# A change to a kernel

A Trainium2 kernel in Tile for eight cores. Each change is traced through the code before it is run; then its result is given, and at the end why.

## The inputs

From the reference program:

~~~python
kernel_name = 'mk_audio_tower_d1_tok_audfeat1024_r4_31e672'
~~~

The reference program's inputs, by name, type and shape, before any split over the cores:

~~~text
x: bfloat16 [32, 375, 80]
L0_tok_W1: bfloat16 [640, 256]
L0_tok_b1: bfloat16 [256]
L0_tok_W2: bfloat16 [256, 256]
L0_tok_b2: bfloat16 [256]
L0_tok_gamma: bfloat16 [256]
L0_tok_beta: bfloat16 [256]
L0_attn_kernel: bfloat16 [3, 16, 256, 64]
L0_attn_WO: bfloat16 [1, 1024, 256]
L0_ffn_shared_up: bfloat16 [1, 256, 1024]
L0_ffn_shared_down: bfloat16 [1, 1024, 256]
L0_ffn_routed_up: bfloat16 [8, 256, 1024]
L0_ffn_routed_down: bfloat16 [8, 1024, 256]
L0_ffn_router_w: bfloat16 [256, 8]
~~~

## The kernel

This version passes the check below. Parts that the changes do not touch are left out, as marked.

~~~python
from contextlib import ExitStack
import concourse.bass as bass
import concourse.tile as tile
from concourse import mybir
BF = mybir.dt.bfloat16
F32 = mybir.dt.float32
ACT = mybir.ActivationFunctionType
ALU = mybir.AluOpType
AX = mybir.AxisListType
B, S, H, D = 4, 93, 16, 64
T = B * S
NO = 11
NB = 8 + NO
POOL_COPIES = (0, 1, 2, 5, 8)
SCATTER_AT = {6: (0,), 7: (1,), 8: (2,), 9: (3,), 11: (4,), 13: (5,), 15: (6,), 17: (7,), 19: (8,)}
COPY_AT = {6: (3,), 7: (4,), 9: (6, 5), 11: (8,), 12: (7,), 13: (9,), 15: (10,)}
NS = NB * 64
F16 = mybir.dt.float16
I32 = mybir.dt.int32
TT = 124
EPS = 1e-5
GROUPS = [list(range(8))]
# ... lines 23 to 43 stand in the diff
    with (
# ... lines 45 to 79 stand in the diff
            ds.append(nc.sync.dma_start(out=rw[:], in_=ins["L0_ffn_router_w"].rearrange("(k p) e -> p k e", p=128)))
# ... lines 81 to 197 stand in the diff
            pq = pp.tile([128, T], F32, name="pq")
# ... lines 199 to 205 stand in the diff
            nc.scalar.activation(msq[:], pm[:], ACT.Square)
            nc.vector.tensor_tensor(rstd[:], pq[:], msq[:], ALU.subtract)
# ... lines 208 to 267 stand in the diff
                            for par in range(2):
                                rs = slice(par * 64, par * 64 + 64)
                                nc.tensor.matmul(ps[:, par, j * 93:j * 93 + 93], qk[rs, 0, q * 4 + j, bs], qk[rs, 1, q * 4 + j, bs],
                                                 start=True, stop=True)
                        nc.vector.tensor_reduce(mx[:], ps[:, :, 0:372].rearrange("p a (b c) -> p a b c", c=93), AX.X, ALU.max)
                        nc.vector.tensor_scalar(out=mx[:], in0=mx[:], scalar1=-1.0 / 65536, scalar2=None, op0=ALU.mult)
                        for par in range(2):
# ... lines 275 to 338 stand in the diff
            gs = ep.tile([128, 8, T], BF, name="gs")
            def shared_up(f):
                pu = pp.tile([128, 512], F32, name="pu", tag="u", bufs=2)
                for k in range(2):
                    nc.tensor.matmul(pu[:, 0:T], up0[:, k, f * 128:(f + 1) * 128], xTh[:, k, :], start=k == 0, stop=k == 1)
                nc.scalar.activation(gs[:, f, :], pu[:, 0:T], ACT.Gelu)
            for f in range(4):
                shared_up(f)
            ixf = ep.tile([124, 3, 2], F32, name="ixf")
            nc.vector.tensor_copy(ixf[:], ix[:, :, 0:2])
            oh = ep.tile([124, 3, 2, 8], F32, name="oh")
            nc.vector.tensor_tensor(oh[:], io8[0:124, :].unsqueeze(1).unsqueeze(1).broadcast_to([124, 3, 2, 8]),
                                    ixf[:].unsqueeze(3).broadcast_to([124, 3, 2, 8]), ALU.is_equal)
            mk = ep.tile([124, 3, 8], BF, name="mk")
            nc.vector.tensor_tensor(mk[:], oh[:, :, 0, :], oh[:, :, 1, :], ALU.add)
            pc = pp.tile([128, 8], F32, name="pc", tag="d", bufs=2)
            for t in range(3):
                nc.tensor.matmul(pc[:], ones[0:124, :], mk[:, t, :], start=t == 0, stop=t == 2)
            pq = pp.tile([124, 3, 8], F32, name="pq", tag="d", bufs=2)
            nc.tensor.matmul(pq[:], tri[0:124, 0:124], mk[:], start=True, stop=False)
            nc.tensor.matmul(pq[:, 1, :], ones[0:124, 0:124], mk[:, 0, :], start=False, stop=False)
            nc.tensor.matmul(pq[:, 2, :], ones[0:124, 0:124], mk[:, 0, :], start=False, stop=False)
            nc.tensor.matmul(pq[:, 2, :], ones[0:124, 0:124], mk[:, 1, :], start=False, stop=True)
            for f in range(4, 8):
                shared_up(f)
            cmp = ep.tile([128, 8, 5], F32, name="cmp")
            nc.vector.tensor_tensor(cmp[:], pc[:].unsqueeze(2).broadcast_to([128, 8, 5]),
                                    io64[:].unsqueeze(1).broadcast_to([128, 8, 5]), ALU.is_gt)
            nb = ep.tile([128, 8], F32, name="nb")
            nc.vector.tensor_reduce(nb[:], cmp[:], AX.X, ALU.add)
            en = ep.tile([128, 8], F32, name="en")
            nc.vector.tensor_tensor_scan(en[:], onesf[:].broadcast_to([128, 8]), nb[:], 0.0, ALU.mult, ALU.add)
            st = ep.tile([128, 8], F32, name="st")
            nc.vector.tensor_tensor(st[:], en[:], nb[:], ALU.subtract)
            nc.vector.tensor_tensor(st[:], st[:], io8[:], ALU.subtract)
            nc.vector.tensor_scalar(out=st[:], in0=st[:], scalar1=64.0, scalar2=448.0, op0=ALU.mult, op1=ALU.add)
            sb = ep.tile([124, 3, 8], F32, name="sb")
            nc.vector.scalar_tensor_tensor(out=sb[:], in0=pq[:], scalar=64.0,
                                           in1=st[0:124, :].unsqueeze(1).broadcast_to([124, 3, 8]), op0=ALU.is_ge, op1=ALU.mult)
            nc.vector.tensor_tensor(sb[:], sb[:], pq[:], ALU.add)
            nc.vector.scalar_tensor_tensor(out=sb[:], in0=io8[0:124, :].unsqueeze(1).broadcast_to([124, 3, 8]), scalar=64.0,
                                           in1=sb[:], op0=ALU.mult, op1=ALU.add)
            nc.vector.tensor_tensor(oh[:], oh[:], sb[:].unsqueeze(2).broadcast_to([124, 3, 2, 8]), ALU.mult)
            sl = ep.tile([124, 3, 2], F32, name="sl")
            nc.vector.tensor_reduce(sl[:], oh[:], AX.X, ALU.add)
            pa = [pp.tile([124, 256], F32, name=f"pa{t}", tag="o", bufs=3) for t in range(3)]
            for t in range(3):
                for f in range(8):
                    nc.tensor.matmul(pa[t][:], gs[:, f, t * TT:(t + 1) * TT], dn0[:, f, :], start=f == 0, stop=False)
            G = ep.tile([124, 3, NS], BF, name="G")
            xg = ep.tile([128, 2, NS], BF, name="xg")
            HALF = [(0, 512, 512), (512, 704, 352)]
            def one_hot(o, n):
                for t in range(3):
                    ga = ep.tile([124, 704], BF, name="ga", bufs=2)
                    gb = ep.tile([124, 704], BF, name="gb", bufs=2)
                    nc.vector.tensor_scalar(out=ga[:, 0:n], in0=iotaS[0:124, o:o + n], scalar1=sl[:, t, 0:1], scalar2=None, op0=ALU.is_equal)
                    nc.vector.tensor_scalar(out=gb[:, 0:n], in0=iotaS[0:124, o:o + n], scalar1=sl[:, t, 1:2], scalar2=None, op0=ALU.is_equal)
                    nc.vector.tensor_tensor(G[:, t, o:o + n], ga[:, 0:n], gb[:, 0:n], ALU.add)
            def gather(o, n, w):
                for oc in range(o, o + n, w):
                    for m in range(2):
                        pg = pp.tile([128, 512], F32, name="pg", tag="d", bufs=2)
                        for t in range(3):
                            nc.tensor.matmul(pg[:, 0:w], xfb[0:124, t, m * 128:(m + 1) * 128], G[:, t, oc:oc + w], start=t == 0, stop=t == 2)
                        (nc.vector.tensor_copy if m else nc.scalar.copy)(xg[:, m, oc:oc + w], pg[:, 0:w])
            one_hot(*HALF[0][0:2])
            ce = ep.tile([1, NO, 8], F32, name="ce")
            nc.vector.tensor_tensor(ce[:], iob[:].unsqueeze(2).broadcast_to([1, NO, 8]),
                                    en[0:1, :].unsqueeze(1).broadcast_to([1, NO, 8]), ALU.is_ge)
            be = ep.tile([1, NO], F32, name="be")
            nc.vector.tensor_reduce(be[:], ce[:], AX.X, ALU.add)
            bi = ep.tile([1, NO], I32, name="bi")
            nc.vector.tensor_scalar(out=bi[:], in0=be[:], scalar1=7.0, scalar2=None, op0=ALU.min)
            gather(*HALF[0])
            ex = ep.tile([124, 3, 8], F32, name="ex")
            dn_ = ep.tile([124, 3, 8], F32, name="dn_")
            sm = ep.tile([124, 3], F32, name="sm")
            gt = ep.tile([124, 3, 2], F32, name="gt")
            nc.vector.tensor_tensor(ex[:], m8[:], m8[:, :, 0:1].broadcast_to([124, 3, 8]), ALU.subtract)
            nc.scalar.activation(ex[:], ex[:], ACT.Tanh, scale=0.5)
            one_hot(*HALF[1][0:2])
            nc.vector.tensor_scalar(out=dn_[:], in0=ex[:], scalar1=-1.0, scalar2=1.0, op0=ALU.mult, op1=ALU.add)
            nc.vector.reciprocal(dn_[:], dn_[:])
            nc.vector.scalar_tensor_tensor(out=ex[:], in0=ex[:], scalar=1.0, in1=dn_[:], op0=ALU.add, op1=ALU.mult)
            nc.vector.tensor_reduce(sm[:], ex[:], AX.X, ALU.add)
            nc.vector.reciprocal(sm[:], sm[:])
            nc.vector.tensor_tensor(gt[:], ex[:, :, 0:2], sm[:].unsqueeze(2).broadcast_to([124, 3, 2]), ALU.mult)
            dl = ep.tile([124, 3, 2], F32, name="dl")
            ab2 = ep.tile([124, 3, 2], F32, name="ab2")
            nc.vector.tensor_tensor(dl[:, :, 0], sl[:, :, 1], sl[:, :, 0], ALU.subtract)
            nc.vector.tensor_tensor(dl[:, :, 1], gt[:, :, 1], gt[:, :, 0], ALU.subtract)
            nc.vector.reciprocal(dl[:, :, 0], dl[:, :, 0])
            nc.vector.tensor_tensor(ab2[:, :, 0], dl[:, :, 0], dl[:, :, 1], ALU.mult)
            nc.vector.tensor_tensor(ab2[:, :, 1], ab2[:, :, 0], sl[:, :, 0], ALU.mult)
            nc.vector.tensor_tensor(ab2[:, :, 1], gt[:, :, 0], ab2[:, :, 1], ALU.subtract)
            Gg = ep.tile([124, 3, NS], BF, name="Gg")
            def gate_lines(i):
                o, n, _ = HALF[i // 3]
                t = i % 3
                li = ep.tile([124, 704], BF, name="li", bufs=2)
                nc.scalar.activation(li[:, 0:n], iotaS[0:124, o:o + n], ACT.Identity, scale=ab2[:, t, 0:1], bias=ab2[:, t, 1:2])
                nc.vector.tensor_tensor(Gg[:, t, o:o + n], li[:, 0:n], G[:, t, o:o + n], ALU.mult)
            wbs = {}
            def copy_weights(o):
# ... lines 444 to 446 left out
                _, (ev,) = nc.values_load_multi_w_load_instructions(
                    bi[0:1, o:o + 1], engines=[et], min_val=0, max_val=7,
                    skip_runtime_bounds_check_because="the value was clamped to 7 and counts from 0")
                eng.tensor_copy(wc[:], wr[:, ev, :])
                wbs[o] = wc
            g1s, yTs = {}, {}
            def weights(b):
                return wr[:, b, :] if b < 8 else wbs[b - 8][:]
            def block_up(b):
                wb = weights(b)
                pu = pp.tile([128, 8, 64], F32, name="pub", tag="u", bufs=2)
# ... lines 458 to 463 left out
            def block_down(b):
                wb = weights(b)
                pd = pp.tile([128, 2, 64], F32, name="pd", tag="d", bufs=2)
                for m in range(2):
                    for f in range(8):
                        nc.tensor.matmul(pd[:, m, :], wb[:, 2048 + f * 256 + m * 128:2048 + f * 256 + (m + 1) * 128], g1s[b][:, f, :],
# ... lines 470 to 472 left out
                nc.vector.tensor_copy(yTs[b // 2][:, :, b % 2 * 64:b % 2 * 64 + 64], pd[:])
            def scatter(i):
                n = min(128, NS - i * 128)
                pt = pp.tile([128, 5, 128], BF, name="pt", tag="x", bufs=1)
                for t in range(3):
                    nc.tensor.transpose(pt[0:n, t, 0:TT], Gg[:, t, i * 128:i * 128 + n], ident[0:124, 0:124])
                for m in range(2):
                    nc.tensor.transpose(pt[0:n, 3 + m, :], yTs[i][:, m, 0:n], ident[:])
                ST = ep.tile([128, 3, TT], BF, name="ST", bufs=3)
                nc.scalar.copy(ST[0:n], pt[0:n, 0:3, 0:TT])
                y = ep.tile([128, 2, 128], BF, name="y", bufs=3)
                nc.vector.tensor_copy(y[0:n], pt[0:n, 3:5, :])
                return ST, y
            def combine(i, STy):
                ST, y = STy
                n = min(128, NS - i * 128)
# ... lines 489 to 493 left out
            for b in range(NB + 1):
# ... lines 495 to 500 left out
                for i in list(ys):
                    combine(i, ys.pop(i))
# ... lines 503 to 509 left out
            for i in (8, 9):
                combine(i, ys.pop(i))
            for t in range(3):
                nc.vector.tensor_tensor(ob[0:124, t, :], pa[t][:], acc[0:124, t, :], ALU.add)
            es2.close()
        allo = ep.tile([128, 8, 768], BF, name="allo")
        with tc.collective(replica_groups=GROUPS, shared_outs=[allo[:]], sems=1) as cc:
            (recv,) = cc.sems
            inc = cc.remote_dma_broadcast_einops(allo[:], ob[:].rearrange("p a b -> p (a b)"), remote_sem=recv, repeat="R p f -> S p R f")
            cc.wait_inc(recv, inc, acquire=[allo[:]])
# ... lines 520 to 523 left out
~~~

## The check

Each version is built for the chip and then run in the instruction-level simulator with its race detector on. The run must end, and the outputs must be finite and agree with the reference within bounds. A version can fail by a data race, a semaphore race, a deadlock, NaN or inf, wrong values, a read of memory that it has not written, or a refusal by the build. The simulator fills memory that was never written with NaN and refuses most reads of bytes that still belong to an earlier tile. Tile gives a tile its slot at its first write; tiles of one tag take their slots in the order in which the code first writes them, while other ready work may be reordered; a deadlock over slots is found when the kernel is built.

## Change 1, to the kernel above

~~~diff
--- before.py
+++ after.py
@@ -23,21 +23,8 @@
 def input_shard_spec():
     return {"x": (("core_a", "core_b", "hbm"), None, None)}
 LIMIT = 40.0
-def attn_pv(nc, tc, sp, pp, pT, v, ones, attnT, b, q, bs):
-    po = pp.tile([128, 4, 93], F32, name="po", tag="A", bufs=4)
-    pd = pp.tile([128, 4, 93], F32, name="pd", tag="A", bufs=4)
-    for par in range(2):
-        ps_ = slice(par * 64, par * 64 + 64)
-        nc.tensor.matmul(pd[ps_, :, :], ones[0:93, 0:64], pT[:, par, q * 4:q * 4 + 4, :], start=True, stop=True)
-    for j in range(4):
-        for par in range(2):
-            ps_ = slice(par * 64, par * 64 + 64)
-            hh = (q * 4 + j) * 2 + par
-            nc.tensor.matmul(po[ps_, j, :], v[:, b, hh * 64:hh * 64 + 64], pT[:, par, q * 4 + j, :], start=True, stop=True)
-    rc = sp.tile([128, 4, 93], F32, name="rc", bufs=2)
-    nc.scalar.activation(rc[:], pd[:], ACT.Ln)
-    nc.scalar.activation(rc[:], rc[:], ACT.Exp, scale=-1.0)
-    nc.vector.tensor_tensor(attnT[:, q * 4:q * 4 + 4, bs], po[:], rc[:], ALU.mult)
+def sync_dep(tc, inst, on, kind=mybir.DependencyClass.Sync):
+    tc.add_manual_dep(inst.ins, on.ins.name, mybir.DependencyInfo(kind, mybir.DependencyReason.DATA), reason="order")
 def kernel(tc, ins, outs):
     nc = tc.nc
     out = outs[0]
@@ -45,35 +32,33 @@
         tc.sbuf_pool(name="w", bufs=1) as wp,
         tc.sbuf_pool(name="s", bufs=1) as sp,
     ):
-        nc.scalar.preload_act_table_set("natural_log_exp_and_others")
-        x = ins["x"]
         es = ExitStack()
         ep = es.enter_context(tc.sbuf_pool(name="e", bufs=1))
+        x = ins["x"]
         xs = ep.tile([94, B, 320], BF, name="xs")
         nc.vector.memset(xs[64:94, :, 240:320], 0.0)
         nc.sync.dma_start(out=xs[0:93, :, :], in_=x[:, 0:372, :].rearrange("b (j f) d -> j b (f d)", f=4))
-        nc.sync.dma_start(out=xs[93:94, :, 0:240], in_=x[:, 372:375, :].rearrange("b f d -> b (f d)").unsqueeze(0))
         CH = [(0, 107), (107, 107), (214, 106)]
         w1 = ep.tile([107, 3, 2, 256], BF, name="w1")
         W1 = ins["L0_tok_W1"].rearrange("(h r) n -> r h n", h=2)
+        vec = ep.tile([4, 256], BF, name="vec")
+        w2 = ep.tile([128, 2, 256], BF, name="w2")
         for c, (o, n) in enumerate(CH):
-            nc.scalar.dma_start(out=w1[0:n, c, :, :], in_=W1[o:o + n])
-        vec = sp.tile([8, 128], BF, name="vec")
+            nc.sync.dma_start(out=w1[0:n, c, :, :], in_=W1[o:o + n])
+        nc.scalar.dma_start(out=xs[93:94, :, 0:240], in_=x[:, 372:375, :].rearrange("b f d -> b (f d)").unsqueeze(0))
         for i, nm in enumerate(["L0_tok_b1", "L0_tok_b2", "L0_tok_gamma", "L0_tok_beta"]):
-            nc.gpsimd.dma_start(out=vec[2 * i:2 * i + 2, :], in_=ins[nm].rearrange("(a p) -> a p", p=128))
-        w2 = ep.tile([128, 2, 256], BF, name="w2")
+            nc.scalar.dma_start(out=vec[i:i + 1, :], in_=ins[nm].rearrange("(a p) -> a p", a=1))
         nc.scalar.dma_start(out=w2[:], in_=ins["L0_tok_W2"].rearrange("(k p) n -> p k n", p=128))
-        wqkv = ep.tile([128, 3, 2, 1024], BF, name="wqkv")
-        for i in range(3):
-            for k in range(2):
-                nc.sync.dma_start(
-                    out=wqkv[:, i, k, :].rearrange("p (h d) -> p h d", d=64),
-                    in_=ins["L0_attn_kernel"][i, :, k * 128:(k + 1) * 128, :].rearrange("h p d -> p h d"))
+        nc.scalar.preload_act_table_set("natural_log_exp_and_others")
+        wqkv = ep.tile([128, 3, 16, 2, 64], BF, name="wqkv")
         wo = wp.tile([128, 8, 256], BF, name="wo")
         rw = wp.tile([128, 2, 8], BF, name="rw")
         up0 = wp.tile([128, 2, 1024], BF, name="up0")
         dn0 = wp.tile([128, 8, 256], BF, name="dn0")
         wr = wp.tile([128, 8, 4096], BF, name="wr")
+        for i in range(3):
+            nc.sync.dma_start(out=wqkv[:, i].rearrange("p h k d -> p h (k d)"),
+                              in_=ins["L0_attn_kernel"][i].rearrange("h (p k) d -> p h (k d)", k=2))
         def late_loads(after):
             wov = ins["L0_attn_WO"][0].rearrange("(d p two) m -> two d p m", two=2, p=8)
             ds = [nc.sync.dma_start(out=wo[t * 64:(t + 1) * 64, :, :], in_=wov[t]) for t in range(2)]
@@ -81,117 +66,141 @@
             for e in range(9):
                 us = ins["L0_ffn_shared_up"][0] if e == 0 else ins["L0_ffn_routed_up"][e - 1]
                 dd = ins["L0_ffn_shared_down"][0] if e == 0 else ins["L0_ffn_routed_down"][e - 1]
-                ds.append(nc.sync.dma_start(out=up0[:] if e == 0 else wr[:, e - 1, 0:2048].rearrange("p (k f) -> p k f", k=2), in_=us.rearrange("(k p) f -> p k f", p=128)))
-                ds.append(nc.sync.dma_start(out=dn0[:] if e == 0 else wr[:, e - 1, 2048:4096].rearrange("p (k m) -> p k m", k=8), in_=dd.rearrange("(k p) m -> p k m", p=128)))
+                ds.append(nc.sync.dma_start(out=up0[:] if e == 0 else wr[:, e - 1, 0:2048].rearrange("p (k f) -> p k f", k=2),
+                                            in_=us.rearrange("(k p) f -> p k f", p=128)))
+                ds.append(nc.sync.dma_start(out=dn0[:] if e == 0 else wr[:, e - 1, 2048:4096].rearrange("p (k m) -> p k m", k=8),
+                                            in_=dd.rearrange("(k p) m -> p k m", p=128)))
             for d in ds:
-                tc.add_manual_dep(d.ins, after.ins.name,
-                                  mybir.DependencyInfo(mybir.DependencyClass.Sync, mybir.DependencyReason.DATA), reason="late")
+                sync_dep(tc, d, after)
         identf = wp.tile([128, 128], F32, name="identf")
         nc.gpsimd.memset(identf[:], 0.0)
         nc.gpsimd.affine_select(out=identf[:], in_=identf[:], compare_op=ALU.not_equal, fill=1.0, base=0,
                                 pattern=[[-1, 128]], channel_multiplier=1)
         ident = wp.tile([128, 128], BF, name="ident")
         nc.vector.tensor_copy(ident[:], identf[:])
+        ones = wp.tile([128, 128], BF, name="ones")
+        nc.vector.memset(ones[:], 1.0)
         onesm = wp.tile([128, 128], BF, name="onesm")
         nc.vector.memset(onesm[:], 1.0 / 256)
-        ones = wp.tile([128, 128], BF, name="ones")
-        nc.vector.memset(ones[:], 1.0)
         onesf = wp.tile([128, 1], F32, name="onesf")
         nc.vector.memset(onesf[:], 1.0)
-        avg4 = wp.tile([4, 4], F32, name="avg4")
-        nc.vector.tensor_scalar(out=avg4[:], in0=identf[0:4, 0:4], scalar1=0.125, scalar2=None, op0=ALU.mult)
         mhalf = wp.tile([128, 2], F32, name="mhalf")
         nc.vector.memset(mhalf[:], -0.5)
         epsc = wp.tile([128, 1], F32, name="epsc")
         nc.vector.memset(epsc[:], EPS)
+        seli = wp.tile([32, 4], I32, name="seli")
+        nc.gpsimd.iota(seli[:], [[-1, 4]], base=4, channel_multiplier=1)
+        sel = wp.tile([32, 4], F32, name="sel")
+        nc.vector.tensor_scalar(out=seli[:], in0=seli[:], scalar1=3, scalar2=None, op0=ALU.bitwise_and)
+        nc.vector.tensor_scalar(out=sel[:], in0=seli[:], scalar1=0.0, scalar2=0.125, op0=ALU.is_equal, op1=ALU.mult)
         iotaS = wp.tile([128, NS], F16, name="iotaS")
-        nc.gpsimd.iota(iotaS[:], [[1, NS]], base=0, channel_multiplier=0, allow_small_or_imprecise_dtypes=True)
         io8 = wp.tile([128, 8], F32, name="io8")
-        nc.gpsimd.iota(io8[:], [[1, 8]], base=0, channel_multiplier=0, allow_small_or_imprecise_dtypes=True)
         io64 = wp.tile([128, 5], F32, name="io64")
-        nc.gpsimd.iota(io64[:], [[64, 5]], base=64, channel_multiplier=0, allow_small_or_imprecise_dtypes=True)
         iob = wp.tile([1, NO], F32, name="iob")
-        nc.gpsimd.iota(iob[:], [[1, NO]], base=0, channel_multiplier=0, allow_small_or_imprecise_dtypes=True)
         tri = wp.tile([128, 128], BF, name="tri")
-        nc.gpsimd.memset(tri[:], 1.0)
-        nc.gpsimd.affine_select(out=tri[:], in_=tri[:], compare_op=ALU.is_gt, fill=0.0, base=0,
-                                pattern=[[1, 128]], channel_multiplier=-1)
+        v = ep.tile([93, B, 16, 65], BF, name="v")
+        def more_constants():
+            nc.gpsimd.memset(v[:, :, :, 64:65], 1.0)
+            nc.gpsimd.iota(iotaS[:], [[1, NS]], base=0, channel_multiplier=0, allow_small_or_imprecise_dtypes=True)
+            nc.gpsimd.iota(io8[:], [[1, 8]], base=0, channel_multiplier=0, allow_small_or_imprecise_dtypes=True)
+            nc.gpsimd.iota(io64[:], [[64, 5]], base=64, channel_multiplier=0, allow_small_or_imprecise_dtypes=True)
+            nc.gpsimd.iota(iob[:], [[1, NO]], base=0, channel_multiplier=0, allow_small_or_imprecise_dtypes=True)
+            nc.gpsimd.memset(tri[:], 1.0)
+            nc.gpsimd.affine_select(out=tri[:], in_=tri[:], compare_op=ALU.is_gt, fill=0.0, base=0,
+                                    pattern=[[1, 128]], channel_multiplier=-1)
+        more_constants()
+        wsq = ep.tile([128, 2], F32, name="wsq")
+        junk = ep.tile([128, 2048], BF, name="junk")
         xT = ep.tile([107, 3, B, 94], BF, name="xT")
         hT = ep.tile([128, 2, T], F32, name="hT")
         hhi = sp.tile([128, 2, T], BF, name="hhi")
         hlo = sp.tile([128, 2, T], BF, name="hlo")
+        xn = ep.tile([128, 2, T], BF, name="xn")
         with tc.psum_pool(name="p1", bufs=1) as pp:
-            pv = pp.tile([128, 8], BF, name="pv", tag="sm")
-            nc.tensor.transpose(pv[:], vec[:], ident[0:8, 0:8])
-            vecT = sp.tile([128, 8], F32, name="vecT")
-            nc.vector.tensor_copy(vecT[:], pv[:])
+            pwm = pp.tile([128, 128], F32, name="pwm")
+            def warm(n, after=None):
+                for _ in range(n):
+                    mm = nc.tensor.matmul(pwm[:], ones[:], ones[:], start=True, stop=True)
+                    if after is not None:
+                        sync_dep(tc, mm, after)
+            warm(34)
             for c, (o, n) in enumerate(CH):
                 pt = pp.tile([107, B, 94], BF, name="pt", bufs=2)
                 for b in range(B):
                     nc.tensor.transpose(pt[0:n, b, :], xs[:, b, o:o + n], ident[0:94, 0:94])
                 (nc.vector.tensor_copy if c != 1 else nc.scalar.copy)(xT[0:n, c, :, :], pt[0:n, :, :])
+            pv = pp.tile([128, 4, 4], BF, name="pv", tag="sm")
+            for m in range(2):
+                nc.tensor.transpose(pv[:, m, :], vec[:, m * 128:(m + 1) * 128], ident[0:4, 0:4])
+                nc.tensor.transpose(pv[:, 2 + m, :], vec[:, m:256:2], ident[0:4, 0:4])
+            vecT = sp.tile([128, 4, 4], F32, name="vecT")
+            nc.vector.tensor_copy(vecT[:], pv[:])
             h1f = ep.tile([128, 2, T], F32, name="h1f")
             h1h = ep.tile([128, 2, T], BF, name="h1h")
             h1l = ep.tile([128, 2, T], BF, name="h1l")
             for m in range(2):
                 ph = pp.tile([128, T], F32, name="ph", bufs=2)
                 i = 0
-                for hf in range(2):
-                    for c, (o, n) in enumerate(CH):
+                for c, (o, n) in enumerate(CH):
+                    for hf in range(2):
                         nc.tensor.matmul(ph[:].rearrange("p (b s) -> p b s", b=B),
                                          w1[0:n, c, hf, m * 128:(m + 1) * 128],
                                          xT[0:n, c, :, hf:hf + 93], start=i == 0, stop=i == 5)
                         i += 1
-                nc.scalar.activation(h1f[:, m, :], ph[:], ACT.Relu, bias=vecT[:, m:m + 1])
+                nc.scalar.activation(h1f[:, m, :], ph[:], ACT.Relu, bias=vecT[:, m, 0:1])
                 nc.vector.tensor_copy(h1h[:, m, :], h1f[:, m, :])
                 nc.vector.tensor_tensor(h1l[:, m, :], h1f[:, m, :], h1h[:, m, :], ALU.subtract)
             h2 = ep.tile([128, 2, T], F32, name="h2")
             st6 = ep.tile([128, 2, 6], F32, name="st6")
             mv = ep.tile([128, 2, 2], F32, name="mv")
-            stat = ep.tile([128, 4], F32, name="stat")
-            for m in range(2):
-                ph = pp.tile([128, T], F32, name="ph", bufs=2)
+            msm = ep.tile([128, 2], F32, name="msm")
+            phs = [pp.tile([128, T], F32, name="ph", bufs=2) for m in range(2)]
+            for m in range(2):
+                ph = phs[m]
                 i = 0
                 for src in (h1h, h1l):
                     for k in range(2):
-                        nc.tensor.matmul(ph[:], w2[:, k, m * 128:(m + 1) * 128], src[:, k, :], start=i == 0, stop=i == 3)
+                        mm = nc.tensor.matmul(ph[:], w2[:, k, m:256:2], src[:, k, :], start=i == 0, stop=i == 3)
                         i += 1
-                nc.scalar.activation(h2[:, m, :], ph[:], ACT.Relu, bias=vecT[:, 2 + m:3 + m])
+                rl = nc.scalar.activation(h2[:, m, :], ph[:], ACT.Relu, bias=vecT[:, 2 + m, 1:2])
                 nc.vector.bn_stats(st6[:, m, :], h2[:, m, :])
                 nc.vector.bn_aggr(mv[:, m, :], st6[:, m, :])
-                nc.vector.tensor_copy(stat[:, m:m + 1], mv[:, m, 0:1])
-                nc.vector.scalar_tensor_tensor(out=stat[:, 2 + m:3 + m], in0=mv[:, m, 0:1], scalar=mv[:, m, 0:1],
-                                               in1=mv[:, m, 1:2], op0=ALU.mult, op1=ALU.add)
+            nc.vector.tensor_tensor(msm[:], mv[:, :, 0], mv[:, :, 0], ALU.mult)
+            nc.vector.tensor_tensor(mv[:, :, 1], mv[:, :, 1], msm[:], ALU.add)
             ps4 = pp.tile([4, 128], F32, name="ps4", tag="sm")
-            nc.tensor.transpose(ps4[:], stat[:], identf[:])
+            nc.tensor.transpose(ps4[:], mv[:].rearrange("p a b -> p (a b)"), identf[:])
             mine = ep.tile([4, 128], F32, name="mine")
-            nc.vector.tensor_copy(mine[:], ps4[:])
-            every = ep.tile([4, 8, 128], F32, name="every")
+            mi = nc.vector.tensor_copy(mine[:], ps4[:])
+            every = ep.tile([32, 128], F32, name="every")
             with tc.collective(replica_groups=GROUPS, shared_outs=[every[:]], sems=1) as cc:
                 (recv,) = cc.sems
-                inc = cc.remote_dma_broadcast_einops(every[:], mine[:], remote_sem=recv, repeat="R p f -> S p R f")
+                inc = cc.remote_dma_broadcast_einops(every[:], mine[:], remote_sem=recv, repeat="R p f -> S (R p) f")
                 cc.wait_inc(recv, inc, acquire=[every[:]])
-            pg = pp.tile([128, 4], F32, name="pg", tag="sm")
-            for r in range(8):
-                nc.tensor.matmul(pg[:], every[:, r, :], avg4[:], start=r == 0, stop=r == 7)
-            g = ep.tile([128, 4], F32, name="g")
-            late_loads(nc.vector.tensor_copy(g[:], pg[:]))
+            for i in range(2):
+                sq = nc.scalar.activation(junk[:], wqkv[:, i].rearrange("p h k d -> p (h k d)"), ACT.Square, accum_out=wsq[:, i:i + 1])
+                sync_dep(tc, sq, rl, mybir.DependencyClass.NoSync)
+            pg = pp.tile([128, 2, 2], F32, name="pg", tag="sm")
+            nc.tensor.matmul(pg[:].rearrange("p a b -> p (a b)"), every[:], sel[:], start=True, stop=True)
+            g = ep.tile([128, 2, 2], F32, name="g")
+            gi = nc.vector.tensor_copy(g[:], pg[:])
+            late_loads(gi)
+            warm(30, after=gi)
             var = ep.tile([128, 2], F32, name="var")
-            ab = ep.tile([128, 4], F32, name="ab")
-            nc.vector.tensor_tensor(var[:], g[:, 0:2], g[:, 0:2], ALU.mult)
-            nc.vector.tensor_tensor(var[:], g[:, 2:4], var[:], ALU.subtract)
+            ab = ep.tile([128, 2, 2], F32, name="ab")
+            nc.vector.tensor_tensor(var[:], g[:, :, 0], g[:, :, 0], ALU.mult)
+            nc.vector.tensor_tensor(var[:], g[:, :, 1], var[:], ALU.subtract)
             nc.scalar.activation(var[:], var[:], ACT.Ln, bias=epsc[:])
             nc.scalar.activation(var[:], var[:], ACT.Exp, scale=-0.5)
-            nc.vector.tensor_tensor(ab[:, 0:2], var[:], vecT[:, 4:6], ALU.mult)
-            nc.vector.tensor_tensor(ab[:, 2:4], g[:, 0:2], ab[:, 0:2], ALU.mult)
-            nc.vector.tensor_tensor(ab[:, 2:4], vecT[:, 6:8], ab[:, 2:4], ALU.subtract)
+            nc.vector.tensor_tensor(ab[:, 0, :], var[:], vecT[:, 2:4, 2], ALU.mult)
+            nc.vector.tensor_tensor(ab[:, 1, :], g[:, :, 0], ab[:, 0, :], ALU.mult)
+            nc.vector.tensor_tensor(ab[:, 1, :], vecT[:, 2:4, 3], ab[:, 1, :], ALU.subtract)
             hsq = ep.tile([128, 2, T], BF, name="hsq")
             for m in range(2):
-                nc.vector.tensor_scalar(out=hhi[:, m, :], in0=h2[:, m, :], scalar1=ab[:, m:m + 1], scalar2=ab[:, 2 + m:3 + m],
+                nc.vector.tensor_scalar(out=hhi[:, m, :], in0=h2[:, m, :], scalar1=ab[:, 0, m:m + 1], scalar2=ab[:, 1, m:m + 1],
                                         op0=ALU.mult, op1=ALU.add)
-                nc.scalar.activation(hsq[:, m, :], h2[:, m, :], ACT.Square, scale=ab[:, m:m + 1], bias=ab[:, 2 + m:3 + m])
-            for m in range(2):
-                nc.vector.tensor_scalar(out=hT[:, m, :], in0=h2[:, m, :], scalar1=ab[:, m:m + 1], scalar2=ab[:, 2 + m:3 + m],
+                nc.scalar.activation(hsq[:, m, :], h2[:, m, :], ACT.Square, scale=ab[:, 0, m:m + 1], bias=ab[:, 1, m:m + 1])
+            for m in range(2):
+                nc.vector.tensor_scalar(out=hT[:, m, :], in0=h2[:, m, :], scalar1=ab[:, 0, m:m + 1], scalar2=ab[:, 1, m:m + 1],
                                         op0=ALU.mult, op1=ALU.add)
                 nc.gpsimd.tensor_tensor(hlo[:, m, :], hT[:, m, :], hhi[:, m, :], ALU.subtract)
             pm = pp.tile([128, T], F32, name="pm")
@@ -199,7 +208,8 @@
             for k in range(2):
                 nc.tensor.matmul(pm[:], onesm[:], hhi[:, k, :], start=k == 0, stop=k == 1)
             for k in range(2):
-                nc.tensor.matmul(pq[:], onesm[:], hsq[:, k, :], start=k == 0, stop=k == 1)
+                hq = nc.tensor.matmul(pq[:], onesm[:], hsq[:, k, :], start=k == 0, stop=k == 1)
+            warm(34, after=hq)
             msq = ep.tile([128, T], F32, name="msq")
             rstd = ep.tile([128, T], F32, name="rstd")
             rstdb = ep.tile([128, T], BF, name="rstdb")
@@ -208,60 +218,133 @@
             nc.scalar.activation(rstd[:], rstd[:], ACT.Ln, bias=epsc[:])
             nc.scalar.activation(rstdb[:], rstd[:], ACT.Exp, scale=-0.5)
             cen = ep.tile([128, 2, T], BF, name="cen")
-            xn = ep.tile([128, 2, T], BF, name="xn")
             for m in range(2):
                 nc.vector.tensor_tensor(cen[:, m, :], hT[:, m, :], pm[:], ALU.subtract)
             for m in range(2):
                 nc.vector.tensor_tensor(xn[:, m, :], cen[:, m, :], rstdb[:], ALU.mult)
-        wsq = ep.tile([128, 2], F32, name="wsq")
-        junk = ep.tile([128, 2048], BF, name="junk")
-        for i in range(2):
-            nc.scalar.activation(junk[:], wqkv[:, i, :, :].rearrange("p a b -> p (a b)"), ACT.Square, accum_out=wsq[:, i:i + 1])
         qk = ep.tile([128, 2, 8, T], BF, name="qk")
-        v = ep.tile([93, B, 1024], BF, name="v")
-        attnT = sp.tile([128, 8, T], BF, name="attnT")
-        flag = sp.tile([1, 1], mybir.dt.int32, name="flag")
+        an = ep.tile([93, B, 1024], BF, name="an")
+        flag = sp.tile([1, 1], I32, name="flag")
+        acc = sp.tile([128, 3, 256], F32, name="acc")
+        xfb = sp.tile([128, 3, 256], BF, name="xfb")
+        xTh = sp.tile([128, 2, T], BF, name="xTh")
+        lg = sp.tile([124, 3, 8], F32, name="lg")
+        m8 = sp.tile([124, 3, 8], F32, name="m8")
+        ix = sp.tile([124, 3, 8], mybir.dt.uint32, name="ix")
+        attnT = ep.tile([128, 8, T], BF, name="attnT")
+        xf = ep.tile([128, 3, 256], F32, name="xf")
+        xTl = ep.tile([128, 2, T], BF, name="xTl")
         ev = 0
         with tc.psum_pool(name="p2", bufs=1) as pp:
-            pw = pp.tile([1, 2], F32, name="pw", tag="A", bufs=4)
+            def attn_pv(b, q, pT):
+                for hv in range(2):
+                    po = pp.tile([93, 2, 2, 65], F32, name="po", tag="A", bufs=3)
+                    for j in range(2):
+                        for par in range(2):
+                            jj = q * 4 + hv * 2 + j
+                            nc.tensor.matmul(po[:, j, par, :], pT[:, par, hv * 2 + j, :], v[:, b, jj * 2 + par, :], start=True, stop=True)
+                    rc = ep.tile([93, 4], F32, name="rc", bufs=2)
+                    pf = po[:].rearrange("p a b c -> p (a b) c")
+                    nc.vector.reciprocal(rc[:], pf[:, :, 64])
+                    h0 = q * 8 + hv * 4
+                    nc.vector.tensor_tensor(an[:, b, h0 * 64:h0 * 64 + 256].rearrange("p (h d) -> p h d", d=64), pf[:, :, 0:64],
+                                            rc[:].unsqueeze(2).broadcast_to([93, 4, 64]), ALU.mult)
+            def attn_tr(b):
+                pt = pp.tile([128, 8, 94], BF, name="pt", tag="x", bufs=1)
+                for p in range(8):
+                    nc.tensor.transpose(pt[:, p, 0:93], an[:, b, p * 128:(p + 1) * 128], ident[0:93, 0:93])
+                nc.scalar.copy(attnT[:, :, b * S:(b + 1) * S], pt[:, :, 0:93])
+            def ln2_a(t):
+                ts = slice(t * TT, (t + 1) * TT)
+                ph = pp.tile([124, 256], F32, name="ph", tag="A", bufs=3)
+                for p in range(8):
+                    nc.tensor.matmul(ph[:], attnT[:, p, ts], wo[:, p, :], start=p == 0, stop=False)
+                for src in (hhi, hlo):
+                    for m in range(2):
+                        nc.tensor.matmul(ph[:, m:256:2], src[:, m, ts], ident[:], start=False, stop=src is hlo and m == 1)
+                nc.scalar.copy(acc[0:124, t, :], ph[:])
+                s6 = ep.tile([124, 6], F32, name="s6", bufs=2)
+                m2 = ep.tile([124, 2], F32, name="m2", bufs=2)
+                r2 = ep.tile([124, 1], F32, name="r2", bufs=2)
+                nc.vector.bn_stats(s6[:], ph[:])
+                nc.vector.bn_aggr(m2[:], s6[:])
+                nc.vector.tensor_scalar(out=r2[:], in0=m2[:, 1:2], scalar1=EPS, scalar2=None, op0=ALU.add)
+                nc.gpsimd.tensor_tensor(r2[:], r2[:], mhalf[0:124, 0:1], ALU.pow)
+                nc.vector.tensor_scalar(out=xf[0:124, t, :], in0=ph[:], scalar1=m2[:, 0:1], scalar2=r2[:],
+                                        op0=ALU.subtract, op1=ALU.mult)
+                nc.gpsimd.tensor_tensor(acc[0:124, t, :], acc[0:124, t, :], xf[0:124, t, :], ALU.add)
+            def ln2_b(t):
+                ts = slice(t * TT, (t + 1) * TT)
+                px = pp.tile([128, 2, TT], F32, name="px", tag="x", bufs=1)
+                for k in range(2):
+                    nc.tensor.transpose(px[:, k, :], xf[0:124, t, k * 128:(k + 1) * 128], identf[0:124, 0:124])
+                nc.scalar.copy(xTh[:, :, ts], px[:])
+                nc.vector.tensor_tensor(xTl[:, :, ts], px[:], xTh[:, :, ts], ALU.subtract)
+                nc.scalar.copy(xfb[0:124, t, :], xf[0:124, t, :])
+                pl = pp.tile([124, 8], F32, name="pl", tag="A", bufs=3)
+                i = 0
+                for src in (xTh, xTl):
+                    for k in range(2):
+                        nc.tensor.matmul(pl[:], src[:, k, ts], rw[:, k, :], start=i == 0, stop=i == 3)
+                        i += 1
+                nc.vector.tensor_copy(lg[:, t, :], pl[:])
+                nc.vector.max(m8[:, t, :], lg[:, t, :])
+                nc.vector.max_index(ix[:, t, :], m8[:, t, :], lg[:, t, :])
+            for j in range(8):
+                for i in range(2):
+                    pq = pp.tile([128, T], F32, name="pq", tag="A", bufs=3)
+                    for k in range(2):
+                        nc.tensor.matmul(pq[:], wqkv[:, i, 2 * j:2 * j + 2, k, :], xn[:, k, :], start=k == 0, stop=k == 1)
+                    (nc.vector.tensor_copy if ev % 2 else nc.scalar.copy)(qk[:, i, j, :], pq[:])
+                    ev += 1
+            def v_half(b, j):
+                pq = pp.tile([93, 512], F32, name="pvv", tag="A", bufs=3)
+                for k in range(2):
+                    nc.tensor.matmul(pq[:], xn[:, k, b * S:(b + 1) * S], wqkv[:, 2, 8 * j:8 * j + 8, k, :], start=k == 0, stop=k == 1)
+                (nc.vector.tensor_copy if j else nc.scalar.copy)(v[:, b, 8 * j:8 * j + 8, 0:64], pq[:].rearrange("p (h d) -> p h d", d=64))
+            def scores(b, q):
+                bs = slice(b * S, (b + 1) * S)
+                ps = pp.tile([93, 2, 512], F32, name="ps", bufs=2)
+                for j in range(4):
+                    for par in range(2):
+                        rs = slice(par * 64, par * 64 + 64)
+                        nc.tensor.matmul(ps[:, par, j * 93:j * 93 + 93], qk[rs, 1, q * 4 + j, bs], qk[rs, 0, q * 4 + j, bs],
+                                         start=True, stop=True)
+                pT = ep.tile([93, 2, 4, 93], BF, name="pT", bufs=3)
+                nc.scalar.activation(pT[:].rearrange("p a b c -> p a (b c)"), ps[:, :, 0:372], ACT.Exp, scale=1.0 / 65536)
+                return pT
+            pTs = {}
+            for i in range(9):
+                b, q = i // 2, i % 2
+                if i < 8:
+                    pTs[i] = scores(b, q)
+                    v_half(b, q)
+                if i >= 2 and i % 2 == 0 and i < 8:
+                    pass
+                if i >= 1:
+                    if (i - 1) % 2 == 0:
+                        pass
+                    attn_pv((i - 1) // 2, (i - 1) % 2, pTs.pop(i - 1))
+                    if (i - 1) % 2 == 1:
+                        attn_tr((i - 1) // 2)
+                        if (i - 1) // 2 >= 1:
+                            ln2_a((i - 1) // 2 - 1)
+                        if (i - 1) // 2 >= 2:
+                            ln2_b((i - 1) // 2 - 2)
+            ln2_b(1)
+            ln2_b(2)
+            pw = pp.tile([1, 2], F32, name="pw", tag="x", bufs=1)
             nc.tensor.matmul(pw[:], onesf[:], wsq[:], start=True, stop=True)
             nrm = ep.tile([1, 2], F32, name="nrm")
             nc.vector.tensor_copy(nrm[:], pw[:])
             nc.vector.tensor_tensor(nrm[:, 0:1], nrm[:, 0:1], nrm[:, 1:2], ALU.mult)
             nc.vector.tensor_scalar(out=flag[:], in0=nrm[:, 0:1], scalar1=(LIMIT * 256 / 1.05) ** 2, scalar2=None, op0=ALU.is_gt)
             fl = nc.values_load(flag[0:1, 0:1], min_val=0, max_val=1, skip_runtime_bounds_check_because="the comparison writes 0 or 1")
-            for j in range(8):
-                for i in range(2):
-                    pq = pp.tile([128, T], F32, name="pq", tag="A", bufs=4)
-                    for k in range(2):
-                        nc.tensor.matmul(pq[:], wqkv[:, i, k, j * 128:(j + 1) * 128], xn[:, k, :], start=k == 0, stop=k == 1)
-                    (nc.vector.tensor_copy if ev % 2 else nc.scalar.copy)(qk[:, i, j, :], pq[:])
-                    ev += 1
-            for b in range(B):
-                bs = slice(b * S, (b + 1) * S)
-                for j in range(2):
-                    pq = pp.tile([93, 512], F32, name="pvv", tag="A", bufs=4)
-                    for k in range(2):
-                        nc.tensor.matmul(pq[:], xn[:, k, bs], wqkv[:, 2, k, j * 512:(j + 1) * 512], start=k == 0, stop=k == 1)
-                    nc.vector.tensor_copy(v[:, b, j * 512:(j + 1) * 512], pq[:])
-                pT = ep.tile([93, 2, 8, 93], BF, name="pT", bufs=2)
-                for q in range(2):
-                    ps = pp.tile([93, 2, 512], F32, name="ps", bufs=2)
-                    for j in range(4):
-                        for par in range(2):
-                            rs = slice(par * 64, par * 64 + 64)
-                            nc.tensor.matmul(ps[:, par, j * 93:j * 93 + 93], qk[rs, 1, q * 4 + j, bs], qk[rs, 0, q * 4 + j, bs],
-                                             start=True, stop=True)
-                    nc.scalar.activation(pT[:, :, q * 4:q * 4 + 4, :].rearrange("p a b c -> p a (b c)"), ps[:, :, 0:372],
-                                         ACT.Exp, scale=1.0 / 65536)
-                    attn_pv(nc, tc, ep, pp, pT, v, ones, attnT, b, q, bs)
-        with tc.If(fl > 0):
-            with tc.psum_pool(name="pf", bufs=1) as pp:
+            with tc.If(fl > 0):
                 for b in range(B):
                     bs = slice(b * S, (b + 1) * S)
-                    pT = ep.tile([93, 2, 8, 93], BF, name="pT", bufs=2)
                     for q in range(2):
-                        ps = pp.tile([93, 2, 512], F32, name="fps", bufs=1)
+                        ps = pp.tile([93, 2, 512], F32, name="ps", bufs=2)
                         mx = ep.tile([93, 2, 4], F32, name="mx")
                         pe = ep.tile([93, 2, 4, 93], BF, name="pe")
                         for j in range(4):
@@ -275,64 +358,24 @@
                             for j in range(4):
                                 nc.scalar.activation(pe[:, par, j, :], ps[:, par, j * 93:j * 93 + 93], ACT.Exp, scale=1.0 / 65536,
                                                      bias=mx[:, par, j:j + 1])
-                        pt = pp.tile([93, 8, 94], BF, name="fpt", bufs=1)
+                        pt = pp.tile([93, 8, 94], BF, name="fpt", tag="x", bufs=1)
+                        pT = ep.tile([93, 2, 4, 93], BF, name="pT", bufs=3)
                         for par in range(2):
                             for j in range(4):
                                 nc.tensor.transpose(pt[:, par * 4 + j, 0:93], pe[:, par, j, :], ident[0:93, 0:93])
                         for par in range(2):
-                            nc.vector.tensor_copy(pT[:, par, q * 4:q * 4 + 4, :], pt[:, par * 4:par * 4 + 4, 0:93])
-                        attn_pv(nc, tc, ep, pp, pT, v, ones, attnT, b, q, bs)
+                            nc.vector.tensor_copy(pT[:, par, :, :], pt[:, par * 4:par * 4 + 4, 0:93])
+                        attn_pv(b, q, pT)
+                    attn_tr(b)
+                for t in range(3):
+                    ln2_a(t)
+                    ln2_b(t)
+            pre = nc.scalar.preload_act_table_set("gelu_and_others")
         es.close()
         ep = es.enter_context(tc.sbuf_pool(name="f", bufs=1))
-        acc = ep.tile([128, 3, 256], F32, name="acc")
-        xf = ep.tile([128, 3, 256], F32, name="xf")
-        xfb = ep.tile([128, 3, 256], BF, name="xfb")
-        xTh = ep.tile([128, 2, T], BF, name="xTh")
-        xTl = ep.tile([128, 2, T], BF, name="xTl")
         ob = ep.tile([128, 3, 256], BF, name="ob")
-        nc.vector.memset(ob[96:128, :, :], 0.0)
+        nc.gpsimd.memset(ob[96:128, :, :], 0.0)
         with tc.psum_pool(name="p4", bufs=1) as pp:
-            lg = ep.tile([124, 3, 8], F32, name="lg")
-            m8 = ep.tile([124, 3, 8], F32, name="m8")
-            ix = ep.tile([124, 3, 8], mybir.dt.uint32, name="ix")
-            for t in range(3):
-                ts = slice(t * TT, (t + 1) * TT)
-                ph = pp.tile([124, 256], F32, name="ph", tag="o", bufs=3)
-                for p in range(8):
-                    nc.tensor.matmul(ph[:], attnT[:, p, ts], wo[:, p, :], start=p == 0, stop=False)
-                for src in (hhi, hlo):
-                    for m in range(2):
-                        nc.tensor.matmul(ph[:, m * 128:(m + 1) * 128], src[:, m, ts], ident[:], start=False, stop=src is hlo and m == 1)
-                cp = nc.scalar.copy(acc[0:124, t, :], ph[:])
-                if t == 0:
-                    pre = nc.scalar.preload_act_table_set("gelu_and_others")
-                    tc.add_manual_dep(pre.ins, cp.ins.name,
-                                      mybir.DependencyInfo(mybir.DependencyClass.NoSync, mybir.DependencyReason.DATA), reason="after the last Exp")
-                s6 = ep.tile([124, 6], F32, name="s6", bufs=2)
-                m2 = ep.tile([124, 2], F32, name="m2", bufs=2)
-                r2 = ep.tile([124, 1], F32, name="r2", bufs=2)
-                nc.vector.bn_stats(s6[:], ph[:])
-                nc.vector.bn_aggr(m2[:], s6[:])
-                nc.vector.tensor_scalar(out=r2[:], in0=m2[:, 1:2], scalar1=EPS, scalar2=None, op0=ALU.add)
-                nc.gpsimd.tensor_tensor(r2[:], r2[:], mhalf[0:124, 0:1], ALU.pow)
-                nc.vector.tensor_scalar(out=xf[0:124, t, :], in0=ph[:], scalar1=m2[:, 0:1], scalar2=r2[:],
-                                        op0=ALU.subtract, op1=ALU.mult)
-                nc.scalar.copy(xfb[0:124, t, :], xf[0:124, t, :])
-                nc.gpsimd.tensor_tensor(acc[0:124, t, :], acc[0:124, t, :], xf[0:124, t, :], ALU.add)
-                px = pp.tile([128, 2, TT], F32, name="px", tag="u", bufs=2)
-                for k in range(2):
-                    nc.tensor.transpose(px[:, k, :], xf[0:124, t, k * 128:(k + 1) * 128], identf[0:124, 0:124])
-                nc.scalar.copy(xTh[:, :, ts], px[:])
-                nc.vector.tensor_tensor(xTl[:, :, ts], px[:], xTh[:, :, ts], ALU.subtract)
-                pl = pp.tile([124, 8], F32, name="pl", tag="d", bufs=2)
-                i = 0
-                for src in (xTh, xTl):
-                    for k in range(2):
-                        nc.tensor.matmul(pl[:], src[:, k, ts], rw[:, k, :], start=i == 0, stop=i == 3)
-                        i += 1
-                nc.vector.tensor_copy(lg[:, t, :], pl[:])
-                nc.vector.max(m8[:, t, :], lg[:, t, :])
-                nc.vector.max_index(ix[:, t, :], m8[:, t, :], lg[:, t, :])
             es2 = ExitStack()
             ET = mybir.EngineType
             es2.enter_context(tc.manual_schedule(engines={ET.PE, ET.Activation, ET.DVE, ET.Pool}))
~~~

### Trace

1. Hunks in order.
   - `attn_pv` leaves module level and `sync_dep` appears.
   - Loads: `vec` becomes [4,256], `W1` loads move to sync, and `wqkv` becomes [128,3,16,2,64].
   - Constants: `avg4` is replaced by `seli`/`sel`; `v` becomes [93,4,16,65] with a Pool memset of column 64.
   - Pool p1: `pwm` and `warm`, a new `pv` layout, strided `w2`, interleaved `mv`, `every` [32,128], one `pg` matmul.
   - Pool p2: new `attn_pv`, `attn_tr`, `ln2_a`, `ln2_b`, a pipelined loop, and the `If` inside p2 with tags A (3), x (1), ps (2).
   - Pool f/p4: LN2 code removed, `acc`, `xfb`, `xTh`, `lg`, `m8`, `ix` moved to `sp`, and the `ob` memset on Pool.

2. Channel order. `w2[:, k, m:256:2]` gives 128 columns m, m+2, ..., so `h2[p, m]` holds channel 2p+m; input rows stay k*128+p, as `h1h[:, k, :]` has them. Does every per-channel vector follow? `pv[:, 2 + m, :]` transposes `vec[:, m:256:2]`, so row p holds channel 2p+m with columns b1, b2, gamma, beta. `bias=vecT[:, 2 + m, 1:2]`, `vecT[:, 2:4, 2]` and `vecT[:, 2:4, 3]` pick b2, gamma and beta. The first layer uses `vecT[:, m, 0:1]` from the unstrided transpose. The orders agree.

3. `pv` is bf16 written by PE transposes of four elements. The Trainium skill's PSUM page says such transposes write two slots as one 4-byte word. Rows start at 0, 8, 16 and 24 bytes and have even length, so every word is aligned.

4. `wqkv` loads `"h (p k) d -> p h (k d)"` with k=2: partition p, slot k holds channel 2p+k, which is `xn[:, k, :]`. The 128 elements of (k d) are contiguous on both sides. `wqkv[:, i, 2*j:2*j+2, k, :]` is [128,2,64], giving M=128 as heads 2j and 2j+1. The V operand is [128,8,64], N=512, one bank.

5. Statistics. `mv[:, :, 1]` becomes variance plus mean squared, from `msm`. The transpose of [128,4] gives rows mean0, sq0, mean1, sq1. The broadcast `"R p f -> S (R p) f"` fills 8*4=32 rows of `every`. `seli` = 4+q-i; masked by 3 it is zero exactly when q%4==i: q=0 column 0 gives 4, q=17 column 1 gives 20, q=31 column 3 gives 32. So `sel` selects 0.125 on the right rows, and `pg[:, a, b]` is the mean over cores. `g[:, :, 0]` and `g[:, :, 1]` are read accordingly. Every row comes from one of the eight sends, and `cc.wait_inc(... acquire=[every[:]])` closes the read.

6. Is `bitwise_and` legal in place on int32? Vector raw-bit mode is exact for it, and the integer `3` is given as the scalar. How the builder encodes that immediate is not printed; the following `is_equal` takes small exact integers.

7. PSUM in p1: `pwm` 1, `pt` 2, `sm` 1, `ph` 2, `pm` 1, `pq` 1, eight banks. `pv`, `ps4` and `pg` follow each other in `sm`, each read before the next is written. The four `ph` tiles fit two slots, because the list only names two and slots come at the first write. `warm` touches only `pwm`, which nothing reads; its added edges point to `gi` and `hq`, both earlier in the code. No cycle arises there. `sq` after `rl` is one engine, in code order.

8. PSUM in p2: A 3, x 1, ps 2*2 (4096 bytes each), eight banks. `po` is 4*65*4=1040 bytes, within a bank. Each `po` matmul has `start=True`, clearing bits only; no group accumulates over another, so values stay.

9. Attention indices. `scores` puts key t on partitions and query s on the free axis. `pT[:, par, hv * 2 + j, :]` as stationary gives s on partitions; N=65 of `v[:, b, jj * 2 + par, :]`. For q=1, hv=1, j=1, par=1: jj=7, head 15; h0=12, slot 3, head 15 in `an`. Column 64 is the sum of the weights, because Pool memset wrote it to 1.0. Both V copies write only `0:64`, so all 65 are written.

10. Loop: i=0 makes scores(0,0) and v_half(0,0). i=1 makes scores(0,1), v_half(0,1), then attn_pv(0,0), which needs heads 0..7 only. i=2 runs attn_pv(0,1) and attn_tr(0). i=4 ends batch 1 and runs ln2_a(0), columns 0..123, inside 0..185. i=6 runs ln2_a(1), 124..247 inside 0..278, and ln2_b(0). i=8 runs attn_pv(3,1), attn_tr(3), ln2_a(2) and ln2_b(1). All reads of `attnT` have writers.

11. After the loop `ln2_b(1)` runs a second time. Does this corrupt anything? It rewrites `xTh`, `xTl`, `xfb`, `lg`, `m8` and `ix` at t=1 from the same `xf`; nothing accumulates across calls, since `pl` restarts with `start=i == 0`. The repeat costs time only. The residual add is in `ln2_a`, which restarts from `nc.scalar.copy(acc...)`, so the `If` repetition is idempotent too.

12. `attn_tr`: 93 is odd, so the last pair writes slot 93 as zero. Rows of 94 elements start at 188-byte multiples, which are multiples of 4, and slot 93 belongs to the same row. Total 1504 bytes. The copy takes `0:93`. Partition par*64+d matches `wo`, whose rows are `two d`, p.

13. `ln2_a` writes `ph[:, m:256:2]`: transposed channel 2p+m goes to column 2p+m. The p=0 matmul with `start` wrote all 256 columns, so the strided ones add. `xf` is in natural channel order, matching `(k p)` of `rw` and `up0`.

14. Could tags deadlock? Tag x is taken by `pt`, `px` and `pw` in code order; each holder is freed by copies needing only earlier tiles. `pl` in tag A waits for `px` copies, never for a later A tile. `pT` with three slots has at most two live. In the fallback `fpt` is copied out before `attn_tr`'s `pt` is written. No circular wait appears.

15. The `If` now sits inside p2, after `flag` and `values_load`. The Tile page treats an `If` as one discrete unit, so `pre` after it does not enter it. `pre` lost its explicit edge, but the Trainium skill's ScalarE page says a back-end pass places a load before activations that need one.

16. Lifetimes: `attnT`, `xf` and `xTl` die with pool e; the printed later code reads `acc`, `xfb`, `xTh`, `m8` and `ix`, all in `sp`. Whether left-out lines name `xf` is unseen; `acc` already contains it. Space: wp near 80 KiB, sp near 9, e near 90 and f after it near 104, below 208 KiB. The `ob` memset on Pool covers partitions 96..127 in SBUF, and the final adds overwrite up to 123 under tracked dependencies.

17. Weighing: no fault was found. The riskiest new access is the partition-stacked `every[:]` read by the single `pg` matmul, closed by `cc.wait_inc(recv, inc, acquire=[every[:]])`; next is the integer mask immediate. The forecast is a pass.

Verdict before the run: it passes the check (chance of passing: 86 in 100).

### Result

The version was refused by the build.

~~~text
AssertionError: matmul: the stationary operand (lhsT) lowers to [[6144, 128], [128, 2], [1, 64]], which must be a [K, M] pattern with exactly one free dimension (got 3 dims including the partition dim); slice or rearrange lhsT so its free dims merge (the compiler back end: "RHS AP can only have one free dimension")
~~~

## Why change 1 failed

Another version passed the same check. Against the failing version:

~~~diff
--- before.py
+++ after.py
@@ -50,6 +50,7 @@
             nc.scalar.dma_start(out=vec[i:i + 1, :], in_=ins[nm].rearrange("(a p) -> a p", a=1))
         nc.scalar.dma_start(out=w2[:], in_=ins["L0_tok_W2"].rearrange("(k p) n -> p k n", p=128))
         nc.scalar.preload_act_table_set("natural_log_exp_and_others")
+        wqk = ep.tile([128, 2, 2, 1024], BF, name="wqk")
         wqkv = ep.tile([128, 3, 16, 2, 64], BF, name="wqkv")
         wo = wp.tile([128, 8, 256], BF, name="wo")
         rw = wp.tile([128, 2, 8], BF, name="rw")
@@ -177,6 +178,10 @@
                 inc = cc.remote_dma_broadcast_einops(every[:], mine[:], remote_sem=recv, repeat="R p f -> S (R p) f")
                 cc.wait_inc(recv, inc, acquire=[every[:]])
             for i in range(2):
+                for k in range(2):
+                    cpy = nc.vector.tensor_copy(wqk[:, i, k, :].rearrange("p (h d) -> p h d", d=64), wqkv[:, i, :, k, :])
+                    sync_dep(tc, cpy, mi, mybir.DependencyClass.NoSync)
+            for i in range(2):
                 sq = nc.scalar.activation(junk[:], wqkv[:, i].rearrange("p h k d -> p (h k d)"), ACT.Square, accum_out=wsq[:, i:i + 1])
                 sync_dep(tc, sq, rl, mybir.DependencyClass.NoSync)
             pg = pp.tile([128, 2, 2], F32, name="pg", tag="sm")
@@ -294,7 +299,7 @@
                 for i in range(2):
                     pq = pp.tile([128, T], F32, name="pq", tag="A", bufs=3)
                     for k in range(2):
-                        nc.tensor.matmul(pq[:], wqkv[:, i, 2 * j:2 * j + 2, k, :], xn[:, k, :], start=k == 0, stop=k == 1)
+                        nc.tensor.matmul(pq[:], wqk[:, i, k, j * 128:(j + 1) * 128], xn[:, k, :], start=k == 0, stop=k == 1)
                     (nc.vector.tensor_copy if ev % 2 else nc.scalar.copy)(qk[:, i, j, :], pq[:])
                     ev += 1
             def v_half(b, j):
~~~

The build refuses the Q/K projection matmul, `nc.tensor.matmul(pq[:], wqkv[:, i, 2 * j:2 * j + 2, k, :], xn[:, k, :], ...)`. Change 1 laid `wqkv` out as `[128, 3, 16, 2, 64]`, so one partition's row is 3\*16\*2\*64 = 6144 elements, and a step of one head is 2\*64 = 128. Fixing `k` and taking two heads leaves `[[6144, 128], [128, 2], [1, 64]]`: two runs of 64 with a gap of 64 between them. The head step of 128 is not the run length 64, so the two free dims cannot merge. The message states the rule: the stationary operand must be a [K, M] pattern with exactly one free dimension.

The earlier layout `wqkv[:, i, k, j * 128:(j + 1) * 128]` was 128 contiguous elements, which protected the earlier code. The V projection slices the same tile, `wqkv[:, 2, 8 * j:8 * j + 8, k, :]`, but as the moving operand; it is unchanged in the passing version.

The repair cures it: `wqk` `[128, 2, 2, 1024]` is filled by `tensor_copy` from `wqkv[:, i, :, k, :]`, and `wqk[:, i, k, j * 128:(j + 1) * 128]` has one free dim of 128 with the same channel order. The dependency on `mi` only places the copies.

On a chip. The build refuses this version, so no program exists and nothing reaches a chip.

The trace in hindsight. Step 4 went wrong. It wrote that `wqkv[:, i, 2*j:2*j+2, k, :]` "is [128,2,64], giving M=128 as heads 2j and 2j+1", counted the elements, and assumed that two free dims serve as one M. It never computed strides. The declared shape gives them: head step 128, run 64. Step 4 had even noted that (k d) is the contiguous group of 128, so fixing k must break it. The one-free-dim rule itself appears in the message; the Trainium skill does not print it, though its TensorE page describes the weights as per-partition columns.

By contrast `w2[:, k, m:256:2]` is strided but has a single free dim, and the passing diff leaves it alone.

Steps 10 and 11 hold: step 11 says `ln2_b(1)` runs a second time after the loop, and step 10 puts a first one at i=8. Batch 3 ends at i=8, where `(i - 1) // 2 - 2` is 1, so the repeat is real and harmless; the passing diff keeps it. Step 6 left the integer mask's encoding open, and the passing version keeps that line. Step 17 is false with step 4: it found no fault and ranked the read of `every[:]` and the mask immediate as the main risks, and the passing version keeps both.

To carry over. When a change reorders a weight tile's dims, write out the [step, count] list of each stationary matmul operand sliced from it, and check that its free dims merge into one; an element count of 128 does not show that.
